# A change to a kernel

A Trainium2 kernel in raw Bass. Each change is traced through the code before it is run; then its result is given, and at the end why.

## The inputs

From the reference program:

~~~python
kernel_name = 'mk_adj_preln_d2_adj_r2_a414c7'
~~~

The reference program's inputs, by name, type and shape:

~~~text
x: float32 [32, 256, 384]
adj: float32 [32, 256, 256]
L0_gnn_W_left: float32 [2, 384, 384]
L0_gnn_W_right: float32 [2, 384, 384]
L0_gnn_W_lin: float32 [2, 384, 384]
L0_gnn_b_lin: float32 [2, 384]
L0_gnn_ln_a: float32 [2, 384]
L0_gnn_ln_b: float32 [2, 384]
L1_gnn_Wq: float32 [384, 384]
L1_gnn_Wk: float32 [384, 384]
L1_gnn_Wv: float32 [384, 384]
L1_gnn_bv: float32 [384]
L1_gnn_Wo: float32 [384, 384]
L1_gnn_bo: float32 [384]
~~~

## The kernel

This version passes the check below. Parts that the changes do not touch are left out, as marked.

~~~python
from contextlib import ExitStack
import concourse.bass as bass
from concourse import mybir
F32 = mybir.dt.float32
F32R = mybir.dt.float32r
ALU = mybir.AluOpType
ACT = mybir.ActivationFunctionType
AX = mybir.AxisListType
P = 128
GRAPHS, NODES, H = 32, 256, 384
LAYERS, HEADS = 2, 12
D = H // HEADS
KC = H // P
NB = NODES // P
HPC = P // D
PAIRS = HEADS * NB // 2
PPC = PAIRS // KC
# ... lines 18 to 21 left out
TILE = {"T": 0, "G": NB, "H": NB + KC, "U": 2 * NB + KC, "X": 3 * NB + KC}
LAYER_TILES = 4 * NB + KC
# ... lines 24 to 67 stand in the diff
        def sb(name, shape, dt=F32):
            return ctx.enter_context(nc.sbuf_tensor(name, shape, dt))
        def bank(name):
            return ctx.enter_context(nc.psum_tensor(name, [P, 512], F32))
        passed = ctx.enter_context(nc.semaphore("passed"))
        class Count:
            def __init__(self, name, per, first=0, unit=1):
                self.sem = ctx.enter_context(nc.semaphore(name))
                self.per, self.first, self.unit = per, first, unit
            def at(self, n, k):
                return n * (self.per * self.unit) + (k - self.first * self.per) * self.unit
            def due(self, n, k):
                value = self.at(n, k)
                return not isinstance(value, int) or value > 0
# ... lines 82 to 86 left out
        b_v = sb("b_v", [P, H])
        b_o = sb("b_o", [P, H])
# ... lines 89 to 95 stand in the diff
        hT_hi = sb("hT_hi", [P, KC, NODES], F32R)
        hT_lo = sb("hT_lo", [P, KC, NODES], F32R)
        g_hi = sb("g_hi", [P, KC, 2 * NODES], F32R)
        g_lo = sb("g_lo", [P, KC, 2 * NODES], F32R)
# ... lines 100 to 102 left out
        x1 = sb("x1", [P, NB, H])
# ... lines 104 to 112 left out
        adj_c = sb("adj_c", [P, NB, NODES])
        c_stats = sb("c_stats", [P, NB, 6])
# ... lines 115 to 120 stand in the diff
        qk_hi = sb("qk_hi", [P, 2, NODES], F32R)
        qk_lo = sb("qk_lo", [P, 2, NODES], F32R)
        q_stack = sb("q_stack", [P, 2, HPC, NODES], F32R)
        k_stack = sb("k_stack", [P, 2, HPC, NODES], F32R)
        v = sb("v", [P, NB, H])
        neg_t = sb("neg_t", [P, 2, 2, NODES])
        neg_max = sb("neg_max", [P, 2 * PAIRS])
        any_t = sb("any_t", [P, 2 * PAIRS])
        row_sum = sb("row_sum", [P, 2 * PAIRS])
        inv_sum = sb("inv_sum", [P, 2 * PAIRS])
# ... lines 131 to 143 stand in the diff
        pieces = [(k, c) for k in WEIGHTS for c in range(KC)]
        stages = [prob_t[:, :, :, :].rearrange("p a b c -> p (a b c)")[:, i * H:(i + 1) * H] for i in range(5)]
# ... lines 146 to 150 left out
        xres_loaded = Count("xres_loaded", 1, unit=16)
# ... lines 152 to 154 left out
        out_stored = Count("out_stored", 1, first=1, unit=16)
# ... lines 156 to 160 left out
        gnn_full = Count("gnn_full", GNN_TILES)
# ... lines 162 to 172 left out
        h_next = Count("h_next", LAYERS * NB)
        c_chain = Count("c_chain", 5, first=1)
# ... lines 175 to 182 stand in the diff
        score_free = Count("score_free", PAIRS, first=1)
        any_ready = Count("any_ready", PAIRS, first=1)
        prob_ready = Count("prob_ready", PAIRS, first=1)
        pT_full = Count("pT_full", PAIRS, first=1)
# ... lines 187 to 189 left out
        scale_spread = Count("scale_spread", KC, first=1)
# ... lines 191 to 194 left out
            return t, gnn_bank[t % GNN_BANKS]
        def gnn_before(t):
# ... lines 197 to 205 stand in the diff
            eng.wait_ge(vec_loaded.sem, 16 * 8)
        block = ctx.enter_context(nc.Block())
        @block.sync
        def _(sp):
            def load_piece(i):
                if i >= len(stages):
                    sp.wait_ge(piece_lo, i - len(stages) + 1)
                k, c = pieces[i]
                sp.dma_start(stages[i % len(stages)], w[WEIGHTS.index(k), c * P:(c + 1) * P, :])\
# ... lines 215 to 221 stand in the diff
                sp.dma_start(adj_n[:, :, :], adj[n].rearrange("(s p) j -> p s j", p=P)).then_inc(adjn_loaded.sem, 16)
                if att_ready.due(n, 0):
# ... lines 224 to 233 stand in the diff
                if score_full.due(n, (PAIRS - PAIRS, 2 * PPC - PAIRS, PPC)[c]):
                    sp.wait_ge(score_full.sem, score_full.at(n, (PAIRS - PAIRS, 2 * PPC - PAIRS, PPC)[c]))
                    sp.sem_inc(passed, 1)
                for d in range(P // D):
                    for i, (stack, part) in enumerate(((q_stack, (qk_hi, qk_lo)[d % 2]),
# ... lines 239 to 264 stand in the diff
            for i, t in enumerate([b_lin[0], b_lin[1], ln_a[0], ln_a[1], ln_b[0], ln_b[1], b_v, b_o]):
# ... lines 266 to 282 stand in the diff
        def _(pool):
            def build_masks(n):
                pool.wait_ge(adjn_loaded.sem, adjn_loaded.at(n, 1))
                pool.sem_inc(passed, 1)
                pool.wait_ge(adjt_loaded.sem, adjt_loaded.at(n, 1))
                pool.sem_inc(passed, 1)
                if gnn_free.due(n, TILE["U"] + NB + LAYER_TILES - GNN_TILES):
                    pool.wait_ge(gnn_free.sem, gnn_free.at(n, TILE["U"] + NB + LAYER_TILES - GNN_TILES))
                    pool.sem_inc(passed, 1)
                for b in range(NB):
# ... lines 293 to 297 left out
                    last = pool.affine_select(out=mask[:, b, 2 * P:3 * P], in_=adj_n[:, b, b * P:(b + 1) * P],
                                              compare_op=ALU.is_ge, fill=0.0, base=-1, pattern=[[1, P]],
                                              channel_multiplier=-1)
# ... lines 301 to 313 stand in the diff
                            pool.tensor_tensor(acc[:, s, :], x1[:, s, :], b_o[:, :], ALU.add)\
                                .then_inc(acc_ready.sem, 1)
                    elif kind == "T" and step[1] == 0:
                        build_masks(n)
                    elif kind == "E":
                        _, l, j = step
                        pool.wait_ge(u_exp.sem, u_exp.at(n, NB * l + j + 1))
                        pool.tensor_tensor(att[:, j, 0:NODES], att[:, j, 0:NODES], adj_tr[:, j, :], ALU.mult)\
                            .then_inc(att_ready.sem, 1)
                    elif kind == "X":
                        _, l, s = step
                        pool.wait_ge(z_stats.sem, z_stats.at(n, 2 * (NB * l + s) + 2))
                        pool.tensor_tensor(std[:, s:s + 1], mean_var[:, s, 1:2], power[:, 0, 0:1], ALU.pow)\
                            .then_inc(z_std.sem, 1)
                    elif kind == "LNX":
                        ln_x(n + 1)
# ... lines 330 to 335 left out
            pool.memset(ident[:, :], 0.0).then_inc(consts, 1)
            pool.wait_ge(consts, 4)
            pool.affine_select(out=ident[:, :], in_=ident[:, :], compare_op=ALU.not_equal, fill=1.0, base=0,
# ... lines 339 to 350 stand in the diff
                k, c = pieces[i]
                act.wait_ge(piece_loaded[i % len(stages)], 16 * (i // len(stages) + 1))
                act.activation(w_hi[k][:, c, :], stages[i % len(stages)], ACT.Copy).then_inc(piece_hi, 1)
            def transposed_hi(n, l, s):
                t, tile = gnn_tile("T", l, s)
# ... lines 356 to 363 stand in the diff
                    if kind == "T":
                        for s in range(NB):
                            transposed_hi(n, step[1], s)
                    elif kind == "G":
                        _, l, c = step
                        t, tile = gnn_tile("G", l, c)
                        act.wait_ge(gnn_full.sem, gnn_full.at(n, t + 1))
                        act.activation(g_hi[:, c, :], tile[:, :], ACT.Copy).then_inc(gnn_hi.sem, 1)
                    elif kind == "E":
                        _, l, j = step
                        act.wait_ge(u_masked.sem, u_masked.at(n, NB * l + j + 1))
# ... lines 375 to 390 stand in the diff
                            act.wait_ge(spread[1].sem, spread[1].at(n, SPREAD_DMAS))
# ... lines 392 to 399 stand in the diff
                        if pT_full.due(n, k - 1):
                            act.wait_ge(pT_full.sem, pT_full.at(n, k - 1))
                        for i in range(2):
                            col = 2 * k + i
                            ins = act.activation(prob[:, k % 2, i, :], neg_t[:, k % 2, i, :], ACT.Exp,
                                                 bias=neg_max[:, col:col + 1], scale=-1.0,
                                                 accum_out=row_sum[:, col:col + 1])
                        ins.then_inc(prob_ready.sem, 1)
                    elif kind == "P":
# ... lines 409 to 441 stand in the diff
                k, c = pieces[i]
# ... lines 443 to 445 left out
            def pre_norm_stats(n, src, st, mv, var, chain):
                for s in range(NB):
                    dve.bn_stats(st[:, s, :], src[:, s, :]).then_inc(chain.sem, 1)
                for s in range(NB):
                    dve.wait_ge(chain.sem, chain.at(n, s + 1))
                    dve.sem_inc(passed, 1)
# ... lines 452 to 462 left out
            def lo_relu(dst, tile, hi, cols, free):
                dve.scalar_tensor_tensor(out=dst[:, :, cols], in0=tile[:, 0:H].rearrange("p (c m) -> p c m", c=KC),
                                         scalar=0.0, in1=hi[:, :, cols].bitcast(F32),
                                         op0=ALU.max, op1=ALU.subtract).then_inc(free.sem, 1)
            def gnn_norm_stats(n, l, s):
                t, tile = gnn_tile("X", l, s)
# ... lines 469 to 480 left out
            def gnn_norm_finish(n, l, s):
                t, _ = gnn_tile("X", l, s)
# ... lines 483 to 485 left out
                dve.scalar_tensor_tensor(out=rstd[:, s:s + 1], in0=std[:, s:s + 1], scalar=(H / (H - 1.0)) ** 0.5,
                                         in1=eps_sum[:, s:s + 1], op0=ALU.mult, op1=ALU.add).then_inc(z_den.sem, 1)
# ... lines 488 to 493 left out
                if l < LAYERS - 1:
                    fin.then_inc(h_next.sem, 1)
                else:
# ... lines 497 to 507 stand in the diff
                    if kind == "CLN":
                        if h_next.due(n, 0):
                            dve.wait_ge(h_next.sem, h_next.at(n, 0))
# ... lines 511 to 518 stand in the diff
                    elif kind == "T":
                        l = step[1]
                        for s in range(NB):
                            _, tile = gnn_tile("T", l, s)
                            dve.wait_ge(gnn_hi.sem, gnn_hi.at(n, SPLITS * l + s + 1))
                            lo_relu(hT_lo, tile, hT_hi, node_cols(s), gnn_free)
                    elif kind == "G":
                        _, l, c = step
                        _, tile = gnn_tile("G", l, c)
# ... lines 528 to 530 left out
                    elif kind == "H":
                        _, l, s = step
                        t, tile = gnn_tile("H", l, s)
                        dve.wait_ge(gnn_full.sem, gnn_full.at(n, t + 1))
                        dve.tensor_tensor(h_lin[:, s, 0:H], tile[:, 0:H], b_lin[l][:, :], ALU.add)\
                            .then_inc(gnn_free.sem, 1)
                    elif kind == "U":
                        _, l, j = step
                        t, tile = gnn_tile("U", l, j)
                        i = NB * l + j
                        dve.wait_ge(gnn_full.sem, gnn_full.at(n, t + 1))
# ... lines 542 to 549 left out
                    elif kind == "XN":
                        gnn_norm_finish(n, *step[1:])
# ... lines 552 to 574 stand in the diff
                        dve.wait_ge(adjc_loaded.sem, adjc_loaded.at(n, 1))
                        dve.sem_inc(passed, 1)
                        if prob_ready.due(n, k - 1):
                            dve.wait_ge(prob_ready.sem, prob_ready.at(n, k - 1))
                            dve.sem_inc(passed, 1)
                        dve.wait_ge(score_full.sem, score_full.at(n, k + 1))
                        dve.sem_inc(passed, 1)
                        for i in range(2):
                            col = 2 * k + i
                            ins = dve.tensor_tensor_reduce(neg_t[:, k % 2, i, :],
                                                           score_bank[k % 2][:, i * NODES:(i + 1) * NODES],
# ... lines 586 to 591 stand in the diff
                    elif kind == "R":
                        c = step[1]
                        cols = slice(2 * PPC * c, 2 * PPC * (c + 1))
                        dve.wait_ge(prob_ready.sem, prob_ready.at(n, PPC * (c + 1)))
                        dve.reciprocal(inv_sum[:, cols], row_sum[:, cols]).then_inc(inv_ready.sem, 1)
                        dve.wait_ge(inv_ready.sem, inv_ready.at(n, c + 1))
                        dve.wait_ge(any_ready.sem, any_ready.at(n, PPC * (c + 1)))
                        dve.scalar_tensor_tensor(out=row_scale[:, cols], in0=any_t[:, cols], scalar=0.0,
                                                 in1=inv_sum[:, cols], op0=ALU.is_gt, op1=ALU.mult)\
# ... lines 601 to 634 stand in the diff
                terms = [(c, a, b) for c in range(chunks) for a, b in ((0, 0), (0, 1), (1, 0))]
                for i, (c, a, b) in enumerate(terms):
                    ins = pe.matmul(dst, stationary(a, c), moving(b, c), start=i == 0, stop=i == len(terms) - 1)
# ... lines 638 to 645 stand in the diff
                        for s in range(NB):
                            t, tile = gnn_tile("T", l, s)
                            if l == 0:
                                pe.wait_ge(x_normed.sem, x_normed.at(n, s + 1))
                            else:
                                pe.wait_ge(h_next.sem, h_next.at(n, NB * (l - 1) + s + 1))
# ... lines 652 to 656 left out
                            ins.then_inc(gnn_full.sem, 1)
                    elif kind == "G":
                        _, l, c = step
                        t, tile = gnn_tile("G", l, c)
                        if c == 0:
                            pe.wait_ge(gnn_free.sem, gnn_free.at(n, gnn_tile("T", l, NB - 1)[0] + 1))
# ... lines 663 to 673 left out
                        t, tile = gnn_tile("H", l, s)
# ... lines 675 to 678 left out
                    elif kind == "U":
                        _, l, j = step
                        t, tile = gnn_tile("U", l, j)
                        if j == 0:
                            pe.wait_ge(gnn_free.sem, gnn_free.at(n, gnn_tile("G", l, KC - 1)[0] + 1))
# ... lines 684 to 686 left out
                        product(tile[:, 0:3 * P], lambda a, k: hT[a][:, k, node_cols(j)],
                                lambda b, k: gT[b][:, k, first:first + 3 * P]).then_inc(gnn_full.sem, 1)
                    elif kind == "X":
                        _, l, s = step
                        t, tile = gnn_tile("X", l, s)
                        pe.wait_ge(att_ready.sem, att_ready.at(n, NB * (l + 1)))
                        pe.wait_ge(gnn_free.sem, gnn_free.at(n, gnn_tile("H", l, NB - 1)[0] + 1))
                        if gnn_free.due(n, gnn_before(t) + 1):
                            pe.wait_ge(gnn_free.sem, gnn_free.at(n, gnn_before(t) + 1))
                        for j in range(NB):
                            at = (s if j == 0 else 1 - s) * P
                            ins = pe.matmul(tile[:, 0:H + 1], att[:, j, at:at + P], h_lin[:, j, 0:H + 1],
# ... lines 699 to 733 stand in the diff
                        c, qb, pr = k // PPC, k % PPC // 2, k % 2
                        if k % PPC == 0:
# ... lines 736 to 739 left out
                        for i in range(2):
                            g = 2 * pr + i
                            ins = pe.matmul(score_bank[k % 2][:, i * NODES:(i + 1) * NODES],
                                            q_stack[:, c % 2, g, at:at + P], k_stack[:, c % 2, g, :],
                                            start=True, stop=True)
                        ins.then_inc(score_full.sem, 1)
                    elif kind == "P":
# ... lines 747 to 750 left out
                        for b in range(NB):
                            for i in range(2):
                                at = (2 * b + i) * P
                                ins = pe.transpose(pT_bank[:, at:at + P], prob[:, k % 2, i, b * P:(b + 1) * P], ident[:, :])
# ... lines 755 to 793 stand in the diff
    from concourse.bass_utils import run_bass_kernel_spmd
# ... lines 795 to 817 left out
~~~

## The check

Each version is built for the chip and then run in the instruction-level simulator with its race detector on. The run must end, and the outputs must be finite and agree with the reference within bounds. A version can fail by a data race, a semaphore race, a deadlock, NaN or inf, wrong values, a read of memory that it has not written, or a refusal by the build. The simulator fills memory that was never written with NaN and refuses most reads of bytes that still belong to an earlier tile.

## Change 1, to the kernel above

~~~diff
--- before.py
+++ after.py
@@ -24,44 +24,44 @@
 GNN_TILES = LAYERS * LAYER_TILES
 GNN_BANKS = 3
 SPLITS = NB + KC
-PROJ = {("CT", 0): 0, ("CT", 1): 1, ("QK", 0): 2, ("QK", 1): 3, ("V", 0): 4, ("V", 1): 5, ("QK", 2): 6,
-        ("O", 0): 7, ("O", 1): 8, ("O", 2): 9, ("Y", 0): 10, ("Y", 1): 11}
-PROJ_TILES = len(PROJ)
+PROJ = {("CT", 0): 0, ("CT", 1): 1, ("QK", 0): 2, ("QK", 1): 3, ("V", 0): 4, ("V", 1): 5, ("QK", 2): 6}
+OUT = {("O", 0): 0, ("O", 1): 1, ("O", 2): 2, ("Y", 0): 3, ("Y", 1): 4}
 PROJ_SPLIT = {("CT", 0): 0, ("CT", 1): 1, ("QK", 0): 2, ("QK", 1): 3, ("QK", 2): 4}
 GNN_W = ["left0", "right0", "lin0", "left1", "right1", "lin1"]
 WEIGHTS = GNN_W + ["q", "k", "v", "o"]
 FIRST_WEIGHTS = 3
 SPREAD_DMAS = 2 * P // D
-def attention_step(k):
-    return ([("S", k)] if k < PAIRS else []) + ([("P", k - 1)] if k else []) + ([("EX", k)] if k < PAIRS else [])
 ORDER = (
-    [("CLN",), ("T", 0), ("G", 0, 0), ("CNORM",), ("G", 0, 1), ("CT",), ("G", 0, 2), ("QK", 0), ("H", 0, 0),
-     ("QK", 1), ("H", 0, 1), ("U", 0, 0), ("E", 0, 0), ("U", 0, 1), ("E", 0, 1), ("V", 0)]
-    + attention_step(0) + [("V", 1)] + attention_step(1)
-    + [("X", 0, 0), ("X", 0, 1), ("XN", 0, 0), ("QK", 2), ("XN", 0, 1)]
-    + attention_step(2) + attention_step(3) + [("T", 1), ("G", 1, 0)]
-    + attention_step(4) + [("G", 1, 1), ("R", 0), ("O", 0)]
-    + attention_step(5) + [("G", 1, 2)]
-    + attention_step(6) + [("H", 1, 0)]
-    + attention_step(7) + [("H", 1, 1)]
-    + attention_step(8) + [("R", 1), ("O", 1), ("U", 1, 0), ("E", 1, 0)]
-    + attention_step(9) + [("U", 1, 1), ("E", 1, 1), ("LNX",)]
-    + attention_step(10) + attention_step(11)
-    + [("X", 1, 0), ("X", 1, 1), ("XN", 1, 0), ("XN", 1, 1)]
-    + attention_step(12) + [("R", 2), ("O", 2), ("Y", 0), ("Y", 1)]
+    ("T", 0), ("CLN",), ("last", "S", 10), ("G", 0, 0), ("last", "EX", 10), ("CNORM",), ("G", 0, 1),
+    ("last", "A", 10), ("CT", 0), ("last", "P", 10), ("CT", 1), ("last", "S", 11), ("QK", 0), ("last", "EX", 11),
+    ("G", 0, 2), ("last", "A", 11), ("last", "P", 11), ("H", 0, 0), ("last", "R", 2), ("H", 0, 1), ("last", "O", 2),
+    ("U", 0, 0), ("E", 0, 0), ("U", 0, 1), ("E", 0, 1),
+    ("S", 0), ("last", "Y", 0), ("EX", 0), ("QK", 1), ("A", 0), ("P", 0),
+    ("S", 1), ("X", 0, 0), ("EX", 1), ("X", 0, 1), ("XN", 0, 0), ("XN", 0, 1), ("last", "Y", 1), ("A", 1), ("P", 1),
+    ("S", 2), ("V", 0), ("EX", 2), ("V", 1), ("A", 2), ("P", 2), ("T", 1), ("ACC",),
+    ("S", 3), ("G", 1, 0), ("EX", 3), ("G", 1, 1), ("A", 3), ("P", 3),
+    ("S", 4), ("R", 0), ("G", 1, 2), ("EX", 4), ("O", 0), ("A", 4), ("P", 4),
+    ("S", 5), ("H", 1, 0), ("EX", 5), ("QK", 2), ("A", 5), ("P", 5),
+    ("S", 6), ("H", 1, 1), ("EX", 6), ("U", 1, 0), ("E", 1, 0), ("A", 6), ("P", 6),
+    ("S", 7), ("U", 1, 1), ("EX", 7), ("E", 1, 1), ("A", 7), ("P", 7),
+    ("S", 8), ("R", 1), ("LNX",), ("EX", 8), ("O", 1), ("X", 1, 0), ("A", 8), ("P", 8),
+    ("S", 9), ("X", 1, 1), ("EX", 9), ("XN", 1, 0), ("XN", 1, 1), ("A", 9), ("P", 9),
 )
 GNN_STEPS = {"T", "G", "H", "U", "E", "X", "XN"}
 NEXT_STEPS = {"LNX"}
-def steps_of(gnn, attention, following):
+def steps_of(n, gnn=True, attention=True, last=True, following=True):
     for s in ORDER:
-        if s[0] in GNN_STEPS:
+        if s[0] == "last":
+            if last:
+                yield n - 1, s[1:]
+        elif s[0] in GNN_STEPS:
             if gnn:
-                yield s
+                yield n, s
         elif s[0] in NEXT_STEPS:
             if following:
-                yield s
+                yield n, s
         elif attention:
-            yield s
+            yield n, s
 def build(nc, x, adj, adj_t, w, vec, out):
     ctx = ExitStack()
     with ctx:
@@ -89,7 +89,6 @@
         ident = sb("ident", [P, P])
         power = sb("power", [P, 2, NB])
         x_in = sb("x_in", [P, NB, H])
-        x_res = sb("x_res", [P, NB, H])
         adj_n = sb("adj_n", [P, NB, NODES])
         adj_tr = sb("adj_tr", [P, NB, NODES])
         mask = sb("mask", [P, NB, 3 * P])
@@ -115,6 +114,7 @@
         c_mv = sb("c_mv", [P, NB, 2])
         c_var = sb("c_var", [P, NB])
         c_rstd = sb("c_rstd", [P, NB])
+        c_norm = sb("c_norm", [P, NB, H])
         acc = sb("acc", [P, NB, H])
         cT_hi = sb("cT_hi", [P, KC, NODES], F32R)
         cT_lo = sb("cT_lo", [P, KC, NODES], F32R)
@@ -131,13 +131,12 @@
         row_scale = sb("row_scale", [P, 2 * PAIRS])
         prob = sb("prob", [P, 2, 2, NODES])
         prob_t = sb("prob_t", [P, NB, HPC, NODES])
-        c_norm = prob_t[:, 0, 0:3, :].rearrange("p a b -> p (a b)").rearrange("p (s h) -> p s h", s=NB)
         scale_t = sb("scale_t", [P, NODES])
         o_raw = sb("o_raw", [P, NODES])
         oT_hi = sb("oT_hi", [P, KC, NODES], F32R)
         oT_lo = sb("oT_lo", [P, KC, NODES], F32R)
         gnn_bank = [bank(f"gnn_bank{i}") for i in range(GNN_BANKS)]
-        proj_bank = [bank(f"proj_bank{i}") for i in range(2)]
+        proj_bank, out_bank = bank("proj_bank"), bank("out_bank")
         score_bank = [bank(f"score_bank{i}") for i in range(2)]
         pT_bank = bank("pT_bank")
         vec_loaded = Count("vec_loaded", 0)
@@ -175,8 +174,10 @@
         c_rstd_ready = Count("c_rstd_ready", 1, first=1)
         c_normed = Count("c_normed", NB, first=1)
         acc_ready = Count("acc_ready", NB, first=1)
-        proj_full = Count("proj_full", PROJ_TILES, first=1)
-        proj_free = Count("proj_free", PROJ_TILES, first=1)
+        proj_full = Count("proj_full", len(PROJ), first=1)
+        proj_free = Count("proj_free", len(PROJ), first=1)
+        out_full = Count("out_full", len(OUT), first=1)
+        out_free = Count("out_free", len(OUT), first=1)
         proj_hi = Count("proj_hi", len(PROJ_SPLIT), first=1)
         spread = [Count("spread0", 2 * SPREAD_DMAS, first=1, unit=16), Count("spread1", SPREAD_DMAS, first=1, unit=16)]
         score_full = Count("score_full", PAIRS, first=1)
@@ -197,9 +198,6 @@
             if t >= GNN_BANKS:
                 return t - GNN_BANKS
             return max(u for u in range(GNN_TILES) if u % GNN_BANKS == t) - GNN_TILES
-        def proj_tile(*key):
-            t = PROJ[key]
-            return t, proj_bank[t % 2]
         def node_cols(s):
             return slice((NB - 1 - s) * P, (NB - s) * P)
         def vec_loaded_all(eng):
@@ -215,7 +213,7 @@
                     .then_inc(piece_loaded[i % len(stages)], 16)
             def load_x(n):
                 sp.dma_start(x_in[:, :, :], x[n].rearrange("(s p) h -> p s h", p=P)).then_inc(x_loaded.sem, 16)
-            def load_graph(n):
+            def load_adj(n):
                 if mask_ready.due(n, 0):
                     sp.wait_ge(mask_ready.sem, mask_ready.at(n, 0))
                     sp.sem_inc(passed, 1)
@@ -224,10 +222,13 @@
                     sp.wait_ge(att_ready.sem, att_ready.at(n, 0))
                     sp.sem_inc(passed, 1)
                 sp.dma_start(adj_tr[:, :, :], adj_t[n].rearrange("s p j -> p s j")).then_inc(adjt_loaded.sem, 16)
-                if h_next.due(n, 0):
-                    sp.wait_ge(h_next.sem, h_next.at(n, 0))
+            def load_residual(n):
+                if acc_ready.due(n, NB):
+                    sp.wait_ge(acc_ready.sem, acc_ready.at(n, NB))
                     sp.sem_inc(passed, 1)
-                sp.dma_start(x_res[:, :, :], x[n].rearrange("(s p) h -> p s h", p=P)).then_inc(xres_loaded.sem, 16)
+                    sp.wait_ge(c_normed.sem, c_normed.at(n, NB))
+                    sp.sem_inc(passed, 1)
+                sp.dma_start(x1[:, :, :], x[n].rearrange("(s p) h -> p s h", p=P)).then_inc(xres_loaded.sem, 16)
             def stack_parts(n, c):
                 sp.wait_ge(proj_free.sem, proj_free.at(n, PROJ["QK", c] + 1))
                 sp.sem_inc(passed, 1)
@@ -239,26 +240,30 @@
                                                        (k_stack, (qk_hi, qk_lo)[d // 2]))):
                         sp.dma_start(stack[d * D:(d + 1) * D, c % 2, :, :].bitcast(F32), part[:, i, :].bitcast(F32))\
                             .then_inc(spread[c % 2].sem, 16)
-            def iteration(n, gnn, attention, following):
+            def iteration(n, gnn=True, attention=True, last=True, following=True):
+                if gnn:
+                    load_adj(n)
+                if following:
+                    sp.wait_ge(gnn_full.sem, gnn_full.at(n, NB))
+                    sp.sem_inc(passed, 1)
+                    load_x(n + 1)
                 if attention:
                     if score_free.due(n, 0):
                         sp.wait_ge(score_free.sem, score_free.at(n, 0))
                         sp.sem_inc(passed, 1)
                     sp.dma_start(adj_c[:, :, :], adj[n - 1].rearrange("(s p) j -> p s j", p=P))\
                         .then_inc(adjc_loaded.sem, 16)
+                    stack_parts(n, 0)
+                if last:
+                    sp.wait_ge(out_free.sem, out_free.at(n - 1, len(OUT)))
+                    sp.sem_inc(passed, 1)
+                    sp.dma_start(out[n - 2].rearrange("(s p) h -> p s h", p=P), acc[:, :, :])\
+                        .then_inc(out_stored.sem, 16)
                 if gnn:
-                    load_graph(n)
-                if following:
-                    sp.wait_ge(gnn_full.sem, gnn_full.at(n, NB))
-                    sp.sem_inc(passed, 1)
-                    load_x(n + 1)
+                    load_residual(n)
                 if attention:
-                    for c in range(KC):
-                        stack_parts(n, c)
-                    sp.wait_ge(proj_free.sem, proj_free.at(n, PROJ_TILES))
-                    sp.sem_inc(passed, 1)
-                    sp.dma_start(out[n - 1].rearrange("(s p) h -> p s h", p=P), acc[:, :, :])\
-                        .then_inc(out_stored.sem, 16)
+                    stack_parts(n, 1)
+                    stack_parts(n, 2)
             load_x(0)
             for i in range(len(stages)):
                 load_piece(i)
@@ -266,17 +271,19 @@
                 sp.dma_start(t[:, :], vec[i:i + 1, :].to_broadcast([P, H])).then_inc(vec_loaded.sem, 16)
             for i in range(len(stages), FIRST_WEIGHTS * KC):
                 load_piece(i)
-            load_graph(0)
+            load_adj(0)
+            load_residual(0)
             for i in range(FIRST_WEIGHTS * KC, len(pieces)):
                 load_piece(i)
             sp.wait_ge(gnn_full.sem, gnn_full.at(0, NB))
             sp.sem_inc(passed, 1)
             load_x(1)
-            iteration(1, True, True, True)
+            iteration(1, last=False)
             with sp.Fori(2, GRAPHS - 1) as n:
-                iteration(n, True, True, True)
-            iteration(GRAPHS - 1, True, True, False)
-            iteration(GRAPHS, False, True, False)
+                iteration(n)
+            iteration(GRAPHS - 1, following=False)
+            iteration(GRAPHS, gnn=False, following=False)
+            iteration(GRAPHS + 1, gnn=False, attention=False, following=False)
             sp.wait_ge(out_stored.sem, out_stored.at(GRAPHS, 1))
             sp.sem_inc(passed, 1)
         @block.gpsimd
@@ -301,13 +308,14 @@
                     if b < NB - 1:
                         last.then_inc(mask_part.sem, 1)
                 last.then_inc(mask_ready.sem, 1)
-            def iteration(n, gnn, attention, following):
-                for step in steps_of(gnn, attention, following):
+            def iteration(n, **graphs):
+                for n, step in steps_of(n, **graphs):
                     kind = step[0]
                     if kind == "CLN":
                         pool.wait_ge(c_chain.sem, c_chain.at(n, 5))
                         pool.tensor_tensor(c_rstd[:, :], c_var[:, :], power[:, 1, :], ALU.pow)\
                             .then_inc(c_rstd_ready.sem, 1)
+                    elif kind == "ACC":
                         if out_stored.due(n, 0):
                             pool.wait_ge(out_stored.sem, out_stored.at(n, 0))
                         for s in range(NB):
@@ -339,12 +347,13 @@
                                pattern=[[-1, P]], channel_multiplier=1).then_inc(consts, 1)
             vec_loaded_all(pool)
             ln_x(0)
-            iteration(0, True, False, True)
-            iteration(1, True, True, True)
+            iteration(0, attention=False, last=False)
+            iteration(1, last=False)
             with pool.Fori(2, GRAPHS - 1) as n:
-                iteration(n, True, True, True)
-            iteration(GRAPHS - 1, True, True, False)
-            iteration(GRAPHS, False, True, False)
+                iteration(n)
+            iteration(GRAPHS - 1, following=False)
+            iteration(GRAPHS, gnn=False, following=False)
+            iteration(GRAPHS + 1, gnn=False, attention=False, following=False)
         @block.scalar
         def _(act):
             def split_piece(i):
@@ -356,8 +365,8 @@
                 act.wait_ge(gnn_full.sem, gnn_full.at(n, t + 1))
                 act.activation(hT_hi[:, :, node_cols(s)], tile[:, 0:H].rearrange("p (c m) -> p c m", c=KC), ACT.Relu)\
                     .then_inc(gnn_hi.sem, 1)
-            def iteration(n, gnn, attention, following):
-                for step in steps_of(gnn, attention, following):
+            def iteration(n, **graphs):
+                for n, step in steps_of(n, **graphs):
                     if later_pieces:
                         split_piece(later_pieces.pop(0))
                     kind = step[0]
@@ -375,16 +384,14 @@
                         act.activation(att[:, j, 0:NODES], att[:, j, 0:NODES], ACT.Exp, scale=float(H) ** -0.5)\
                             .then_inc(u_exp.sem, 1)
                     elif kind == "CT":
-                        for s in range(NB):
-                            t, tile = proj_tile("CT", s)
-                            act.wait_ge(proj_full.sem, proj_full.at(n, t + 1))
-                            act.activation(cT_hi[:, :, s * P:(s + 1) * P],
-                                           tile[:, 0:H].rearrange("p (c m) -> p c m", c=KC), ACT.Relu)\
-                                .then_inc(proj_hi.sem, 1)
+                        s = step[1]
+                        act.wait_ge(proj_full.sem, proj_full.at(n, PROJ[step] + 1))
+                        act.activation(cT_hi[:, :, s * P:(s + 1) * P],
+                                       proj_bank[:, 0:H].rearrange("p (c m) -> p c m", c=KC), ACT.Relu)\
+                            .then_inc(proj_hi.sem, 1)
                     elif kind == "QK":
                         c = step[1]
-                        t, tile = proj_tile("QK", c)
-                        act.wait_ge(proj_full.sem, proj_full.at(n, t + 1))
+                        act.wait_ge(proj_full.sem, proj_full.at(n, PROJ[step] + 1))
                         if c == 1:
                             act.wait_ge(spread[0].sem, spread[0].at(n, SPREAD_DMAS))
                         elif c == 2:
@@ -392,8 +399,8 @@
                         else:
                             if spread[0].due(n, 0):
                                 act.wait_ge(spread[0].sem, spread[0].at(n, 0))
-                        act.activation(qk_hi[:, 0, :], tile[:, 0:NODES], ACT.Copy, scale=0.5 * float(H) ** -0.5)
-                        act.activation(qk_hi[:, 1, :], tile[:, NODES:2 * NODES], ACT.Copy).then_inc(proj_hi.sem, 1)
+                        act.activation(qk_hi[:, 0, :], proj_bank[:, 0:NODES], ACT.Copy, scale=0.5 * float(H) ** -0.5)
+                        act.activation(qk_hi[:, 1, :], proj_bank[:, NODES:2 * NODES], ACT.Copy).then_inc(proj_hi.sem, 1)
                     elif kind == "EX":
                         k = step[1]
                         act.wait_ge(score_free.sem, score_free.at(n, k + 1))
@@ -409,33 +416,28 @@
                         k = step[1]
                         c, qb, pr = k // PPC, k % PPC // 2, k % 2
                         act.wait_ge(pT_full.sem, pT_full.at(n, k + 1))
-                        if k % PPC == 0:
-                            if c:
-                                act.wait_ge(proj_full.sem, proj_full.at(n, PROJ["O", c - 1] + 1))
-                            else:
-                                act.wait_ge(proj_full.sem, proj_full.at(n, PROJ["CT", 1] + 1))
+                        if k % PPC == 0 and out_full.due(n, OUT["O", (c - 1) % KC] + 1 - (0 if c else len(OUT))):
+                            act.wait_ge(out_full.sem, out_full.at(n, OUT["O", (c - 1) % KC] + 1 - (0 if c else len(OUT))))
                         act.activation(prob_t[:, :, 2 * pr:2 * pr + 2, qb * P:(qb + 1) * P],
                                        pT_bank[:, :].rearrange("p (a b m) -> p a b m", a=NB, b=2), ACT.Copy)\
                             .then_inc(pT_free.sem, 1)
                     elif kind == "O":
-                        c = step[1]
-                        t, tile = proj_tile("O", c)
-                        act.wait_ge(proj_full.sem, proj_full.at(n, t + 1))
-                        if c:
-                            act.wait_ge(proj_free.sem, proj_free.at(n, PROJ["O", c - 1] + 1))
-                        else:
-                            if proj_free.due(n, PROJ["O", KC - 1] + 1 - PROJ_TILES):
-                                act.wait_ge(proj_free.sem, proj_free.at(n, PROJ["O", KC - 1] + 1 - PROJ_TILES))
-                        act.activation(scale_t[:, :], tile[:, NODES:2 * NODES], ACT.Copy).then_inc(scale_spread.sem, 1)
+                        act.wait_ge(out_full.sem, out_full.at(n, OUT[step] + 1))
+                        before = OUT[step] if step[1] else OUT["O", KC - 1] + 1 - len(OUT)
+                        if out_free.due(n, before):
+                            act.wait_ge(out_free.sem, out_free.at(n, before))
+                        act.activation(scale_t[:, :], out_bank[:, NODES:2 * NODES], ACT.Copy)\
+                            .then_inc(scale_spread.sem, 1)
             later_pieces = list(range(FIRST_WEIGHTS * KC, len(pieces)))
             for i in range(FIRST_WEIGHTS * KC):
                 split_piece(i)
-            iteration(0, True, False, True)
-            iteration(1, True, True, True)
+            iteration(0, attention=False, last=False)
+            iteration(1, last=False)
             with act.Fori(2, GRAPHS - 1) as n:
-                iteration(n, True, True, True)
-            iteration(GRAPHS - 1, True, True, False)
-            iteration(GRAPHS, False, True, False)
+                iteration(n)
+            iteration(GRAPHS - 1, following=False)
+            iteration(GRAPHS, gnn=False, following=False)
+            iteration(GRAPHS + 1, gnn=False, attention=False, following=False)
         @block.vector
         def _(dve):
             def split_piece(i):
@@ -497,11 +499,10 @@
                     fin.then_inc(z_part.sem, 1)
                     dve.wait_ge(z_part.sem, z_part.at(n, s + 1))
                     dve.wait_ge(xres_loaded.sem, xres_loaded.at(n, 1))
-                    dve.wait_ge(acc_ready.sem, acc_ready.at(n, NB))
-                    dve.scalar_tensor_tensor(out=x1[:, s, :], in0=z[:, s, :], scalar=0.0, in1=x_res[:, s, :],
+                    dve.scalar_tensor_tensor(out=x1[:, s, :], in0=z[:, s, :], scalar=0.0, in1=x1[:, s, :],
                                              op0=ALU.max, op1=ALU.add).then_inc(h_next.sem, 1)
-            def iteration(n, gnn, attention, following):
-                for step in steps_of(gnn, attention, following):
+            def iteration(n, **graphs):
+                for n, step in steps_of(n, **graphs):
                     if later_pieces:
                         split_piece(later_pieces.pop(0))
                     kind = step[0]
@@ -511,8 +512,6 @@
                         pre_norm_stats(n, x1, c_stats, c_mv, c_var, c_chain)
                     elif kind == "CNORM":
                         dve.wait_ge(c_rstd_ready.sem, c_rstd_ready.at(n, 1))
-                        if proj_full.due(n, PROJ["O", KC - 1] + 1 - PROJ_TILES):
-                            dve.wait_ge(proj_full.sem, proj_full.at(n, PROJ["O", KC - 1] + 1 - PROJ_TILES))
                         for s in range(NB):
                             dve.tensor_scalar(c_norm[:, s, :], x1[:, s, :], c_mv[:, s, 0:1], c_rstd[:, s:s + 1],
                                               ALU.subtract, ALU.mult).then_inc(c_normed.sem, 1)
@@ -552,23 +551,19 @@
                     elif kind == "LNX":
                         ln_x(n + 1)
                     elif kind == "CT":
-                        for s in range(NB):
-                            _, tile = proj_tile("CT", s)
-                            dve.wait_ge(proj_hi.sem, proj_hi.at(n, s + 1))
-                            lo_relu(cT_lo, tile, cT_hi, slice(s * P, (s + 1) * P), proj_free)
+                        s = step[1]
+                        dve.wait_ge(proj_hi.sem, proj_hi.at(n, PROJ_SPLIT[step] + 1))
+                        lo_relu(cT_lo, proj_bank, cT_hi, slice(s * P, (s + 1) * P), proj_free)
                     elif kind == "QK":
-                        c = step[1]
-                        _, tile = proj_tile("QK", c)
-                        dve.wait_ge(proj_hi.sem, proj_hi.at(n, PROJ_SPLIT["QK", c] + 1))
-                        dve.scalar_tensor_tensor(out=qk_lo[:, 0, :], in0=tile[:, 0:NODES], scalar=0.5 * float(H) ** -0.5,
+                        dve.wait_ge(proj_hi.sem, proj_hi.at(n, PROJ_SPLIT[step] + 1))
+                        dve.scalar_tensor_tensor(out=qk_lo[:, 0, :], in0=proj_bank[:, 0:NODES], scalar=0.5 * float(H) ** -0.5,
                                                  in1=qk_hi[:, 0, :].bitcast(F32), op0=ALU.mult, op1=ALU.subtract)
-                        dve.tensor_tensor(qk_lo[:, 1, :], tile[:, NODES:2 * NODES], qk_hi[:, 1, :].bitcast(F32),
+                        dve.tensor_tensor(qk_lo[:, 1, :], proj_bank[:, NODES:2 * NODES], qk_hi[:, 1, :].bitcast(F32),
                                           ALU.subtract).then_inc(proj_free.sem, 1)
                     elif kind == "V":
                         s = step[1]
-                        t, tile = proj_tile("V", s)
-                        dve.wait_ge(proj_full.sem, proj_full.at(n, t + 1))
-                        dve.tensor_tensor(v[:, s, :], tile[:, 0:H], b_v[:, :], ALU.add).then_inc(proj_free.sem, 1)
+                        dve.wait_ge(proj_full.sem, proj_full.at(n, PROJ[step] + 1))
+                        dve.tensor_tensor(v[:, s, :], proj_bank[:, 0:H], b_v[:, :], ALU.add).then_inc(proj_free.sem, 1)
                     elif kind == "S":
                         k = step[1]
                         qb = k % PPC // 2
@@ -586,6 +581,8 @@
                                                            adj_c[:, qb, :], -2.0, BIG, ALU.add, ALU.min,
                                                            neg_max[:, col:col + 1])
                         ins.then_inc(score_free.sem, 1)
+                    elif kind == "A":
+                        k = step[1]
                         dve.wait_ge(score_free.sem, score_free.at(n, k + 1))
                         dve.tensor_reduce(any_t[:, 2 * k:2 * k + 2], neg_t[:, k % 2, :, :], AX.X, ALU.max,
                                           apply_absolute_value=True).then_inc(any_ready.sem, 1)
@@ -601,34 +598,33 @@
                             .then_inc(scale_ready.sem, 1)
                     elif kind == "O":
                         c = step[1]
-                        _, tile = proj_tile("O", c)
                         dve.wait_ge(scale_spread.sem, scale_spread.at(n, c + 1))
-                        dve.tensor_tensor(o_raw[:, :], tile[:, 0:NODES], scale_t[:, :], ALU.mult)\
-                            .then_inc(proj_free.sem, 1)
-                        dve.wait_ge(proj_free.sem, proj_free.at(n, PROJ["O", c] + 1))
+                        dve.tensor_tensor(o_raw[:, :], out_bank[:, 0:NODES], scale_t[:, :], ALU.mult)\
+                            .then_inc(out_free.sem, 1)
+                        dve.wait_ge(out_free.sem, out_free.at(n, OUT[step] + 1))
                         dve.tensor_copy(oT_hi[:, c, :], o_raw[:, :]).then_inc(o_part.sem, 1)
                         dve.wait_ge(o_part.sem, o_part.at(n, c + 1))
                         dve.tensor_tensor(oT_lo[:, c, :], o_raw[:, :], oT_hi[:, c, :].bitcast(F32), ALU.subtract)\
                             .then_inc(o_split.sem, 1)
                     elif kind == "Y":
                         s = step[1]
-                        t, tile = proj_tile("Y", s)
-                        dve.wait_ge(proj_full.sem, proj_full.at(n, t + 1))
+                        dve.wait_ge(out_full.sem, out_full.at(n, OUT[step] + 1))
                         dve.wait_ge(acc_ready.sem, acc_ready.at(n, NB))
-                        dve.tensor_tensor(acc[:, s, :], tile[:, 0:H], acc[:, s, :], ALU.add)\
-                            .then_inc(proj_free.sem, 1)
+                        dve.tensor_tensor(acc[:, s, :], out_bank[:, 0:H], acc[:, s, :], ALU.add)\
+                            .then_inc(out_free.sem, 1)
             dve.wait_ge(consts, 5)
             ln_x(0)
             later_pieces = list(range(FIRST_WEIGHTS * KC, len(pieces)))
             for i in range(FIRST_WEIGHTS * KC):
                 split_piece(i)
             vec_loaded_all(dve)
-            iteration(0, True, False, True)
-            iteration(1, True, True, True)
+            iteration(0, attention=False, last=False)
+            iteration(1, last=False)
             with dve.Fori(2, GRAPHS - 1) as n:
-                iteration(n, True, True, True)
-            iteration(GRAPHS - 1, True, True, False)
-            iteration(GRAPHS, False, True, False)
+                iteration(n)
+            iteration(GRAPHS - 1, following=False)
+            iteration(GRAPHS, gnn=False, following=False)
+            iteration(GRAPHS + 1, gnn=False, attention=False, following=False)
         @block.tensor
         def _(pe):
             def product(dst, stationary, moving, chunks=KC):
@@ -638,8 +634,8 @@
                 return ins
             hT, cT, gT, oT = (hT_hi, hT_lo), (cT_hi, cT_lo), (g_hi, g_lo), (oT_hi, oT_lo)
             wt = (w_hi, w_lo)
-            def iteration(n, gnn, attention, following):
-                for step in steps_of(gnn, attention, following):
+            def iteration(n, **graphs):
+                for n, step in steps_of(n, **graphs):
                     kind = step[0]
                     if kind == "T":
                         l = step[1]
@@ -699,35 +695,32 @@
                                             start=j == 0, stop=j == NB - 1)
                         ins.then_inc(gnn_full.sem, 1)
                     elif kind == "CT":
-                        for s in range(NB):
-                            t, tile = proj_tile("CT", s)
-                            pe.wait_ge(c_normed.sem, c_normed.at(n, s + 1))
-                            if proj_free.due(n, t - 1):
-                                pe.wait_ge(proj_free.sem, proj_free.at(n, t - 1))
-                            for c in range(KC):
-                                ins = pe.transpose(tile[:, c * P:(c + 1) * P], c_norm[:, s, c * P:(c + 1) * P],
-                                                   ident[:, :])
-                            ins.then_inc(proj_full.sem, 1)
+                        s = step[1]
+                        pe.wait_ge(c_normed.sem, c_normed.at(n, s + 1))
+                        if proj_free.due(n, PROJ[step]):
+                            pe.wait_ge(proj_free.sem, proj_free.at(n, PROJ[step]))
+                        for c in range(KC):
+                            ins = pe.transpose(proj_bank[:, c * P:(c + 1) * P], c_norm[:, s, c * P:(c + 1) * P],
+                                               ident[:, :])
+                        ins.then_inc(proj_full.sem, 1)
                     elif kind == "QK":
                         c = step[1]
-                        t, tile = proj_tile("QK", c)
-                        if proj_free.due(n, t - 1):
-                            pe.wait_ge(proj_free.sem, proj_free.at(n, t - 1))
+                        if proj_free.due(n, PROJ[step]):
+                            pe.wait_ge(proj_free.sem, proj_free.at(n, PROJ[step]))
                         if c == 0:
                             pe.wait_ge(proj_free.sem, proj_free.at(n, PROJ["CT", NB - 1] + 1))
                             if isinstance(n, int) and n == 1:
                                 pe.wait_ge(piece_lo, len(pieces))
                         for i, key in enumerate(("q", "k")):
-                            ins = product(tile[:, i * NODES:(i + 1) * NODES],
+                            ins = product(proj_bank[:, i * NODES:(i + 1) * NODES],
                                           lambda a, k: wt[a][key][:, k, c * P:(c + 1) * P],
                                           lambda b, k: cT[b][:, k, :])
                         ins.then_inc(proj_full.sem, 1)
                     elif kind == "V":
                         s = step[1]
-                        t, tile = proj_tile("V", s)
-                        if proj_free.due(n, t - 1):
-                            pe.wait_ge(proj_free.sem, proj_free.at(n, t - 1))
-                        product(tile[:, 0:H], lambda a, k: cT[a][:, k, s * P:(s + 1) * P],
+                        if proj_free.due(n, PROJ[step]):
+                            pe.wait_ge(proj_free.sem, proj_free.at(n, PROJ[step]))
+                        product(proj_bank[:, 0:H], lambda a, k: cT[a][:, k, s * P:(s + 1) * P],
                                 lambda b, k: wt[b]["v"][:, k, :]).then_inc(proj_full.sem, 1)
                     elif kind == "S":
                         k = step[1]
@@ -755,39 +748,38 @@
                         ins.then_inc(pT_full.sem, 1)
                     elif kind == "O":
                         c = step[1]
-                        t, tile = proj_tile("O", c)
                         pe.wait_ge(scale_ready.sem, scale_ready.at(n, c + 1))
                         pe.wait_ge(pT_free.sem, pT_free.at(n, PPC * (c + 1)))
                         pe.wait_ge(proj_free.sem, proj_free.at(n, PROJ["V", NB - 1] + 1))
-                        if proj_free.due(n, t - 1):
-                            pe.wait_ge(proj_free.sem, proj_free.at(n, t - 1))
+                        if out_free.due(n, OUT[step]):
+                            pe.wait_ge(out_free.sem, out_free.at(n, OUT[step]))
                         for b in range(NB):
                             for g in range(HPC):
                                 head = HPC * c + g
-                                pe.matmul(tile[g * D:(g + 1) * D, 0:NODES], v[:, b, head * D:(head + 1) * D],
+                                pe.matmul(out_bank[g * D:(g + 1) * D, 0:NODES], v[:, b, head * D:(head + 1) * D],
                                           prob_t[:, b, g, :], start=b == 0, stop=b == NB - 1)
                         for qb in range(NB):
                             for g in range(HPC):
                                 col = 2 * PPC * c + HPC * qb + g
-                                ins = pe.matmul(tile[g * D:(g + 1) * D, NODES + qb * P:NODES + (qb + 1) * P],
+                                ins = pe.matmul(out_bank[g * D:(g + 1) * D, NODES + qb * P:NODES + (qb + 1) * P],
                                                 row_scale[:, col:col + 1].to_broadcast([P, D]), ident[:, :],
                                                 start=True, stop=True)
-                        ins.then_inc(proj_full.sem, 1)
+                        ins.then_inc(out_full.sem, 1)
                     elif kind == "Y":
                         s = step[1]
-                        t, tile = proj_tile("Y", s)
                         pe.wait_ge(o_split.sem, o_split.at(n, KC))
-                        if proj_free.due(n, t - 1):
-                            pe.wait_ge(proj_free.sem, proj_free.at(n, t - 1))
-                        product(tile[:, 0:H], lambda a, k: oT[a][:, k, s * P:(s + 1) * P],
-                                lambda b, k: wt[b]["o"][:, k, :]).then_inc(proj_full.sem, 1)
+                        if out_free.due(n, OUT[step]):
+                            pe.wait_ge(out_free.sem, out_free.at(n, OUT[step]))
+                        product(out_bank[:, 0:H], lambda a, k: oT[a][:, k, s * P:(s + 1) * P],
+                                lambda b, k: wt[b]["o"][:, k, :]).then_inc(out_full.sem, 1)
             pe.wait_ge(consts, 5)
-            iteration(0, True, False, True)
-            iteration(1, True, True, True)
+            iteration(0, attention=False, last=False)
+            iteration(1, last=False)
             with pe.Fori(2, GRAPHS - 1) as n:
-                iteration(n, True, True, True)
-            iteration(GRAPHS - 1, True, True, False)
-            iteration(GRAPHS, False, True, False)
+                iteration(n)
+            iteration(GRAPHS - 1, following=False)
+            iteration(GRAPHS, gnn=False, following=False)
+            iteration(GRAPHS + 1, gnn=False, attention=False, following=False)
 def kernel(**inputs):
     import numpy as np
     import concourse.bacc as bacc
~~~

### Trace

1. The hunks in order.
 - Constants: `PROJ` shrinks to 7 tiles and `OUT` gets 5; `ORDER` becomes one list in which `("last", …)` steps belong to n-1; `steps_of` yields (n, step).
 - Buffers: `x_res` goes; `c_norm` gets its own [P, 2, 384] instead of a view of `prob_t`.
 - Banks: two `proj_bank`s become `proj_bank` and `out_bank`. Semaphores: `out_full`, `out_free`.
 - SP: `load_adj`, `load_residual` (x into `x1`), store of `out[n - 2]`, new queue order, extra iteration GRAPHS + 1.
 - Pool: the acc sum moves from CLN to ACC.
 - ACT: CT per tile; P and O wait on `out_full`/`out_free`.
 - DVE: wait removed from CNORM; `x1` added in place; A split from S; O and Y on `out_bank`.
 - PE: the same renaming, single-bank waits.

2. Space. Banks: 3 gnn + 1 + 1 + 2 score + 1 pT = 8, the whole PSUM. SBUF: -3072 bytes for `x_res`, +3072 for `c_norm`; nothing grows.

3. Counts: PAIRS = 12, PPC = 4, KC = 3. With first=1, `proj_free.at(n, t)` = 7(n-1)+t. ORDER visits CT0, CT1, QK0, QK1, V0, V1, QK2, which is 0..6 in `PROJ`. Waiting for `PROJ[step]` frees means that the immediately preceding tile was drained. CT0 at n=1 gives 0 (not due), at n=2 gives 7. For `OUT`, graph step m runs O0, O1 in iteration m and O2, Y0, Y1 in m+1; O0 of m+1 stands after Y1 of m (EX 4 against S 1). The sequence is 0..4, and O0 waits for 5(n-1). Both single banks are ordered.

4. Does any symbolic wait reach the wrong graph? In the loop n=2 is the first trip, with last steps for 1. `before` for ("O", 2) is 2, so `out_free.at(1, 2)` = 2: O0 and O1 of 1. P 0 at n=2 waits for `out_full.at(2, -2)` = 3, which is O2 of 1; at n=1 it is -2 and not due. Last P steps are 10 and 11, never a multiple of 4. At n=30 the value is 5·29-2 = 143, O2 of 29. These agree.

5. `prob_t` doubles as the weight stages. The old P 0 waited on `("CT", 1)`; that wait is gone. Can P 0 of n=1 overwrite a stage not yet split? There are 30 pieces, 9 split first, 21 later, one per step; iteration 0 has 29 steps. PE QK0 at n=1 has `pe.wait_ge(piece_lo, len(pieces))`, and ACT P 0 waits for `pT_full`, incremented by PE after that point. All low parts are done before the write, and each low part had waited for its high part through `piece_hi`.

6. `c_norm` loses CNORM's wait. Its readers are the CT transposes of n-1. DVE passed `proj_hi` for CT1 of n-1, which ACT incremented after `proj_full` of CT1. PE matmuls complete in program order (the Trainium skill, tensor engine page), so both transposes had finished.

7. `x1` as residual destination. Readers of the old value: CLN's bn_stats, CNORM and ACC. `load_residual` waits for `acc_ready.at(n, 2)` = 2n and `c_normed.at(n, 2)` = 2n. CNORM depends through `c_rstd_ready` and `c_chain` on bn_stats. At n=0 both values are 0, and no earlier value exists. DVE's in-place add waits for `xres_loaded.at(n, 1)` = 16n+16, the full count for that DMA; the DMA skill page says only the full 16 means landed. The removed `acc_ready` wait is therefore carried by SP's wait. ACC itself is behind Pool's CLN wait for `c_chain.at(n, 5)`, so it reads finished `x1`.

8. `acc`. ACC(n) waits for `out_stored.at(n, 0)` = 16(n-1). Stores begin in iteration 2, so after iteration n's store there are n-1: n=2 gives 1, n=32 gives 31. Iteration 33 stores `out[31]`, the 32nd, matching the final wait of 16·32. Each store waits for `out_free.at(n-1, 5)`, Y1. Y adds in place after `acc_ready` of its own n. Ordered.

9. Does SP's queue close a cycle? Its order is adj, x(n+1), `adj_c`, stacks 0, store, residual, stacks 1, stacks 2. `adj_c` needs last S 11, before S 0. Stacks 0 need QK0, before S 0. The store needs last Y1, which follows only S 0, S 1 and X 0; those need stacks 0 but not stacks 1. The residual needs ACC, whose Pool predecessors are E 0 and X 0, and the store; T 0 and CLN stand before ACC on Pool too. Stacks 1 are first needed by S 4, later in every queue; QK2 waits on them after S 5. Stacks 2 need QK2 and four scores, and are needed by S 8. No cycle. The next `load_adj` needs only completed steps of iteration n.

10. Do the engines' orders cross? S 0 / Y0: PE and DVE both run S 0, Y0, QK1. O0: PE waits for `scale_ready` (DVE R0 after S 4, needing EX 3) and `pT_free` 4 (P 3); ACT runs EX 4, O0, P 4; DVE runs S 4, R0, O0, A 4. O1 with S 8 is alike. Last O2: last A 11 and P 11 precede R 2, and O2 follows; Y0 needs `o_split`. Pool's T 0 before CLN waits for adjacency loads SP issues first.

11. A after other work: S k writes `neg_t[k % 2]`, A k comes before S k+1 on DVE, and S k+2 is later still. S k waits for `prob_ready.at(n, k - 1)`, EX k-2, so ACT's reads are over. R0 stands after A 3 and waits for `any_ready` 4 and `prob_ready` 4; R1 after A 7; last R 2 after A 11. Counts met.

12. Reused buffers across graphs. `v`: V0's drain waits for `proj_full`, PE issued last O2 earlier and completes in order. `cT`: QK2 and V of n-1 precede CT on PE. `q_stack` slot 0: SP waits for `score_full.at(n, 0)`, all 12 of n-1; c=1 waits for at(n, -4), S 7; c=2 for 4. `qk_hi`: QK0 waits for `spread[0].at(n, 0)`. `scale_t`: `out_free` of the preceding O. `oT`: O0's DVE work follows Y1's drain. `row_scale` columns of O c are rewritten only after DVE drained that O.

13. Operand legality: the in-place `x1` add has identical in and out patterns in SBUF; `out_bank` is touched by PE, ACT and DVE only, with DVE's O read behind `scale_spread`. The waits inside lines 736 to 739 and 747 to 750 are left out and unchanged.

14. Weighing: no step leaves a fault. The riskiest new access is the residual DMA into `x1`, closed by `sp.wait_ge(acc_ready.sem, acc_ready.at(n, NB))` with the `c_normed` wait. The forecast is a pass, with residual doubt over the unprinted waits.

Verdict before the run: it passes the check (chance of passing: 85 in 100).

### Result

The version passed the check.

## Why change 1 passed

A near version deadlocked:

~~~text
DeadlockException: Deadlock detected!
simulate(): machine quiescent with 25 timeline(s) still parked — deadlock:
  core 0 I-1950: parked on SemWait { wait: SyncWait { sync_type: semaphore, id: 128, ant_name: Some("z_std"), wait_mode: sem_ge_reg, wait_value: None, wait_reg: Some("DVE_tmp_1947") }, receive_overhead_ns: 11 }
  core 0 I-231: parked on SemWait { wait: SyncWait { sync_type: semaphore, id: 141, ant_name: Some("out_free"), wait_mode: sem_ge_reg, wait_value: None, wait_reg: Some("SP_tmp_228") }, receive_overhead_ns: 0 }
[cut]
~~~

From that version to this one:

~~~diff
--- before.py
+++ after.py
@@ -36,8 +36,8 @@
     ("last", "A", 10), ("CT", 0), ("last", "P", 10), ("CT", 1), ("last", "S", 11), ("QK", 0), ("last", "EX", 11),
     ("G", 0, 2), ("last", "A", 11), ("last", "P", 11), ("H", 0, 0), ("last", "R", 2), ("H", 0, 1), ("last", "O", 2),
-    ("U", 0, 0), ("E", 0, 0), ("U", 0, 1), ("E", 0, 1), ("ACC",),
+    ("U", 0, 0), ("E", 0, 0), ("U", 0, 1), ("E", 0, 1),
     ("S", 0), ("last", "Y", 0), ("EX", 0), ("QK", 1), ("A", 0), ("P", 0),
     ("S", 1), ("X", 0, 0), ("EX", 1), ("X", 0, 1), ("XN", 0, 0), ("XN", 0, 1), ("last", "Y", 1), ("A", 1), ("P", 1),
-    ("S", 2), ("V", 0), ("EX", 2), ("V", 1), ("A", 2), ("P", 2), ("T", 1),
+    ("S", 2), ("V", 0), ("EX", 2), ("V", 1), ("A", 2), ("P", 2), ("T", 1), ("ACC",),
     ("S", 3), ("G", 1, 0), ("EX", 3), ("G", 1, 1), ("A", 3), ("P", 3),
     ("S", 4), ("R", 0), ("G", 1, 2), ("EX", 4), ("O", 0), ("A", 4), ("P", 4),
~~~

The easiest place to break is the position of `("ACC",)` on Pool. ACC waits for `out_stored.at(n, 0)`, that is 16(n-1). The store that supplies the last 16 is issued in the same iteration n, behind `sp.wait_ge(out_free.sem, out_free.at(n - 1, len(OUT)))`, hence behind DVE's `("last", "Y", 1)`. On DVE that step follows `("XN", 0, 0)` and `("XN", 0, 1)`, whose std comes from Pool's X steps through `z_std`.

The passing order puts ACC after `("T", 1)`, so Pool does X 0 first, DVE passes XN, Y1 drains `out_bank`, SP stores, and ACC proceeds.

The near version had ACC after `("E", 0, 1)`, ahead of X on Pool. The circle was then: ACC waits for the store, the store for Y1, Y1 stands behind XN on DVE, XN waits for `z_std`, and X stands behind ACC. The message shows I-1950 parked on `z_std` with a DVE register and I-231 on `out_free` with an SP register. Pool's park on `out_stored` is likely in the cut part. At n = 1 the wait is for 0 and is skipped, so the circle first closes at n = 2, the loop's first trip; the register waits fit that. The deciding rule, that a blocked step holds back the later steps of its queue, follows from the code's order and the message.

On a chip. No chip run of this version is shown, and a pass in the simulator leaves that open.

The trace in hindsight. The forecast was right. Step 9 decided it, with step 8's count: "The residual needs ACC, whose Pool predecessors are E 0 and X 0, and the store." One statement there is false: last Y1 "follows only S 0, S 1 and X 0". In `ORDER` the steps `("XN", 0, 0)` and `("XN", 0, 1)` also stand before it, with EX, A, P and QK 1. XN is the link through `z_std` that closed the near version's circle, so the step left out the decisive edge although its conclusion holds.

The pass settles, for the simulator, the doubt of step 14 over unprinted waits. Step 7 leaned on `c_chain`, whose later increments are left out; step 13 names two more unprinted stretches, and others, such as the lines of `gnn_norm_finish` before the `rstd` step, go unnamed.

To carry over. When a step that waits for an end-of-pipeline DMA is moved within a shared step order, list the later steps of its own engine and check that none of them feeds, through another engine's queue, the store it waits for.
